# A change to a kernel

A Trainium2 kernel in raw Bass. Each change is traced through the code before it is run; then its result is given, and at the end why.

## The inputs

From the reference program:

~~~python
kernel_name = 'mk_adj_resnorm_d2_adj_r2_a623fd'
_drawn_inputs = setup_inputs
def setup_inputs(seed: int=0):
    np.random.seed(seed)
    _w = jnp.asarray
    def _rec_inputs():
        import jax
        import jax.numpy as jnp
        _gk = jax.random.key(seed)
        x = -0.000929 + 1 * jax.random.normal(jax.random.fold_in(_gk, 1), (8192, 64), jnp.float32)
        _a = jax.random.bernoulli(jax.random.fold_in(_gk, 2), 0.000488281, (8192, 8192))
        _a = jnp.logical_or(_a, jnp.swapaxes(_a, -1, -2))
        _a = jnp.logical_or(_a, jnp.eye(8192, dtype=bool))
        _af = _a.astype(jnp.float32)
        adj = _af
        return (x, adj)
    x, adj = _rec_inputs()
    def _L0_gnn_setup():
        import jax, jax.numpy as jnp
        import numpy as np
        N, D_IN, D_OUT = (8192, 64, 64)
        AVG_DEG = 32.0
        L2_EPS = 1e-12
        key = jax.random.key(seed)
        kx, ka, kw, kb = jax.random.split(key, 4)
        X = jax.random.normal(kx, (N, D_IN), dtype=jnp.float32)
        adj = (jax.random.uniform(ka, (N, N)) < AVG_DEG / N).astype(jnp.float32)
        bound = 1.0 / np.sqrt(2 * D_IN)
        W = jax.random.uniform(kw, (2 * D_IN, D_OUT), dtype=jnp.float32, minval=-bound, maxval=bound)
        b = jax.random.uniform(kb, (D_OUT,), dtype=jnp.float32, minval=-bound, maxval=bound)
        return {'X': X, 'adj': adj, 'W': W, 'b': b}
    _L0_gnn_all = _L0_gnn_setup()
    _L0_gnn_in = {k: v for k, v in _L0_gnn_all.items() if k in ('W', 'b')}
    del _L0_gnn_all
    def _L1_gnn_setup():
        import jax, jax.numpy as jnp
        import numpy as np
        N = 8192
        F = 64
        O = 64
        key = jax.random.key(seed)
        k1, k2, k3 = jax.random.split(key, 3)
        features = jax.random.normal(k1, (N, F), dtype=jnp.float32)
        adj = jax.random.uniform(k2, (N, N), dtype=jnp.float32)
        W = jax.random.normal(k3, (O, 2 * F), dtype=jnp.float32)
        return {'features': features, 'adj': adj, 'W': W}
    _L1_gnn_all = _L1_gnn_setup()
    _L1_gnn_in = {k: v for k, v in _L1_gnn_all.items() if k in ('W',)}
    del _L1_gnn_all
    return {'x': x, 'adj': adj, 'L0_gnn_W': _L0_gnn_in['W'], 'L0_gnn_b': _L0_gnn_in['b'], 'L1_gnn_W': _L1_gnn_in['W']}
def setup_inputs(seed=0):
    import zlib
    import numpy as np
    out = dict(_drawn_inputs(seed))
    spreads = {}
    factors = {'L0_gnn_b': 2.874}
    for name, (base, spread) in spreads.items():
        noise = np.random.default_rng([zlib.crc32(name.encode()), seed]).standard_normal(out[name].shape)
        drawn = base * np.exp(spread * noise) if base else spread * noise
        out[name] = jnp.asarray(drawn.astype(out[name].dtype))
    for name, factor in factors.items():
        out[name] = (out[name] * factor).astype(out[name].dtype)
    return out
~~~

## The kernel

This version passes the check below. Parts that the changes do not touch are left out, as marked.

~~~python
from contextlib import ExitStack
import concourse.bass as bass
from concourse import mybir
F32 = mybir.dt.float32
F16 = mybir.dt.float16
BF16 = mybir.dt.bfloat16
FP8 = mybir.dt.float8e4
U8 = mybir.dt.uint8
U16 = mybir.dt.uint16
U32 = mybir.dt.uint32
I32 = mybir.dt.int32
ALU = mybir.AluOpType
ACT = mybir.ActivationFunctionType
AX_X = mybir.AxisListType.X
N = 8192
F = 64
P = 128
NB = N // P
CH = 2048
NC = N // CH
CB = CH // P
R = 6
BR = 4
NE = NB // BR
START = [0, 12, 20, 28, 36, 44, 52]
LAG = 4
NQ = len(START)
W = 8
HP = 2 * F
XW = HP + 1
GW = HP + XW
PK = P // 8
PKW = PK // 4
TG = 8
NV = NB // TG
VR = 6
LATE = 5
BIT4 = 0x40404040
EPS = 1e-5
YS = 2.0 ** 11
GS = 2.0 ** 7
CS = 2 * YS
YSQ_MAX, YSQ_MIN = 1000.0 * YS * YS, 2.0 ** -14 * YS * YS
W_MAX = 7.9
ROUND = 8388608.0
def low(q):
    return max(0, START[q] - LAG)
def seg(slot):
    return max(q for q in range(NQ) if START[q] <= slot)
def row_seg(n):
    return seg(min(n + 1, NB - 1))
TAIL = low(NQ - 1)
WIDTH = [W] * (NQ - 1) + [NB - TAIL]
ROWS = [START[s + 1] - 1 for s in range(NQ - 1)] + [NB]
BASE = [sum(ROWS[t] * WIDTH[t] * PKW for t in range(s)) for s in range(NQ + 1)]
def piece(slot):
    q = seg(slot)
    end = START[q + 1] if q + 1 < NQ else NB
    j, steps = slot - START[q], end - START[q]
    return j * ROWS[q - 1] // steps, (j + 1) * ROWS[q - 1] // steps
PIECE = max(piece(n)[1] - piece(n)[0] for n in range(START[1], NB))
def turn(slot):
    return slot - START[1]
class Links:
    def __init__(self, eng, sem):
        self.eng, self.sem, self.n = eng, sem, 0
    def __call__(self, ins):
        self.n += 1
        ins.then_inc(self.sem, 1)
        self.eng.wait_ge(self.sem, self.n)
class LoopLinks:
    def __init__(self, eng, sem, settle, base):
        self.eng, self.sem, self.settle, self.base, self.n = eng, sem, settle, base, 0
    def __call__(self, ins):
        self.n += 1
        ins.then_inc(self.sem, 1)
        value = self.base + self.n
        if not isinstance(value, int):
            self.eng.compute_val(value)
            self.settle(self.eng)
        self.eng.wait_ge(self.sem, value)
    def at(self, base):
        self.base, self.n = base, 0
def gnn_kernel(nc, x, adj, w0, b0, w1, out):
    ctx = ExitStack()
    with ctx:
        def sb(name, shape, dt):
            return ctx.enter_context(nc.sbuf_tensor(name, shape, dt))
        def ps(name, shape, dt):
            return ctx.enter_context(nc.psum_tensor(name, shape, dt))
        def sem(name):
            return ctx.enter_context(nc.semaphore(name))
        a_in = sb("a_in", [P, R, CH], F32)
        e8 = sb("e8", [P, NC, CH], FP8)
        pk = sb("pk", [P, 2, NB * PK], U8)
        t_sb = sb("t_sb", [P, 2, NB, P], FP8)
# ... lines 97 to 127 left out
        scratch = store[:, BASE[NQ] - CB * F:BASE[NQ]].bitcast(F32).rearrange("p (b f) -> p b f", f=F)
        v_sb = a_in[:, :, :].rearrange("p c i -> p (c i)").bitcast(FP8).rearrange(
            "p (s b i) -> p s b i", s=VR, i=P)
        o_sb = e8[:, :, :].rearrange("p c i -> p (c i)").bitcast(F32).rearrange("p (s k f) -> p s k f", s=4, f=F)
        sqf = t_sb[:, 0, :, :].rearrange("p b i -> p (b i)").bitcast(F32).rearrange("p (s k f) -> p s k f", s=4, f=F)
        p_ps = ps("p_ps", [P, 2, 512], F32)
# ... lines 134 to 143 left out
        y_ps = [z_ps[:, :, :], u_banks[:, 1, :, :]]
        s_in = [sem(f"s_in{i}") for i in range(R)]
        s_x = [sem(f"s_x{q}") for q in range(NC)]
        s_w = sem("s_w")
# ... lines 148 to 157 left out
        s_ylo = sem("s_ylo")
        s_e = sem("s_e")
        s_half = sem("s_half")
        s_pps = sem("s_pps")
        s_pk = sem("s_pk")
        s_store = sem("s_store")
# ... lines 164 to 197 left out
        def words(ap):
            return ap.rearrange("p b i -> p (b i)").bitcast(U32).rearrange("p (b w) -> p b w", w=P // 4)
        pk_w = pk[:, :, :].rearrange("p s i -> p (s i)").bitcast(U32).rearrange("p (s w) -> p s w", s=2)
        def stored(s, row, rows):
            w = WIDTH[s] * PKW
            return store[:, BASE[s] + row * w:BASE[s] + (row + rows) * w]
        def lows(n):
            return low(row_seg(n))
        def batch_at(n, k):
            if n == BR + 1 + k:
                return 0
            return n // BR - 1 if n % BR == k and n // BR > 1 else None
        def quarters(n, c):
            if n < 2 or n == 2 and c == 0:
                return []
            if n < LATE:
                return [(n - 2, c - 1) if c else (n - 3, 3)]
            if n == LATE and c:
                return [(n - 2, 2 * c - 2), (n - 2, 2 * c - 1)] if c < 3 else [(n - 1, i) for i in range(3)]
            if n == LATE:
                return [(n - 3, 3)]
            return [(n - 1, c - 1) if c else (n - 2, 3)]
        def taken(n):
            if n < 3:
                return []
            return [n - 3] if n <= LATE else [n - 3, n - 2] if n == LATE + 1 else [n - 2]
# ... lines 224 to 234 left out
        GQ = NB // BR
# ... lines 236 to 252 left out
        def count(eng, value):
            if not isinstance(value, int):
                eng.compute_val(value)
            return value
        def settle(eng):
            eng.wait_ge(s_const, 1)
        def if_bad(eng, general):
            eng.wait_ge(s_flag, 1)
            verdict = eng.value_load(bad_i[0:1, 0:1], min_val=0, max_val=P)
            with eng.If(verdict != 0):
                for i in range(4):
                    eng.wait_ge(s_out[i], 16 * NV // 4)
                general()
        block = ctx.enter_context(nc.Block())
        @block.sync
        def _(sp):
            for n in range(NB):
                for c in range(NC):
                    t = n * NC + c
                    if t >= R:
                        sp.wait_ge(s_e, t - R + 1)
                        sp.wait_ge(s_half, t - R + 1)
                    sp.dma_start(a_in[:, t % R, :], adj_v[n, :, c * CH:(c + 1) * CH]).then_inc(s_in[t % R], 16)
            for g in range(NV):
                sp.wait_ge(s_o, g + 1)
# ... lines 278 to 280 left out
            def general_sp():
# ... lines 282 to 285 left out
                for layer in range(2):
                    with sp.Fori(0, NB) as n:
                        for c in range(NC):
                            sp.wait_ge(g_tps, n * GQ + (layer * NB * GQ + 1))
                            sp.dma_start(a_in[:, c, :], adj_v[bass.ds(n, 1), :, c * CH:(c + 1) * CH]
                                         .rearrange("a p c -> (a p) c")).then_inc(g_in[c], 16)
                with sp.Fori(0, NE) as e:
# ... lines 293 to 298 left out
        def _(pe):
            def pack_chunk(n, c):
                pe.wait_ge(s_e, n * NC + c + 1)
                if c % 2 == 0 and n:
                    pe.wait_ge(s_pk, (n - 1) * 2 + c // 2 + 1)
                for b in range(CB):
                    at = ((c % 2) * CB + b) * PK
                    last = nc.tensor.matmul(p_ps[:, c // 2, at:at + PK], e8[:, c, b * P:(b + 1) * P],
                                            pow_bf[:, :], start=True, stop=True)
                last.then_inc(s_pps, 1)
            def sum_quarter(n, i):
                if i == 0:
# ... lines 311 to 315 left out
                for b in range(i * CB, (i + 1) * CB):
                    at = 0 if b < lows(n) else HP
                    last = nc.tensor.matmul(s_ps[:, n % 2, at:GW], t_sb[:, n % 2, b, :], yg[:, b, at:GW],
                                            start=(b == 0), stop=False)
                if i == 3:
                    last = nc.tensor.matmul(s_ps[:, n % 2, HP:GW], id8[:, :], yg[:, n, HP:GW],
                                            start=False, stop=True)
                    last.then_inc(s_sum, 1)
            def catch_up(n, part):
# ... lines 325 to 336 left out
            def transpose_x(g):
                pe.wait_ge(s_x[g * NC // NE], 16)
                if g >= 2:
                    pe.wait_ge((s_xt, s_xtd)[g % 2], g // 2)
                for k in range(BR):
                    last = nc.tensor.transpose(xt_ps[g % 2][0:F, k, :], x_sb[:, g * BR + k, :], ident[:, :])
                last.then_inc(s_xtps, 1)
            def dense_x(g):
                pe.wait_ge((s_xt, s_xtd)[g % 2], g // 2 + 1)
                if g >= 2:
                    pe.wait_ge(s_ylo, g - 1)
                for k in range(BR):
                    last = nc.tensor.matmul(y_ps[g % 2][:, k, :], x_t[:, g % 2, k, :], wy_sb[:, :],
                                            start=True, stop=True)
                last.then_inc(s_yps, 1)
            def dense_products(src, w, bias):
                for k in range(BR):
                    last = nc.tensor.matmul(z_flat[:, k * F:(k + 1) * F], src[:, k, :], w[:, :],
                                            start=True, stop=not bias)
                    if bias:
                        last = nc.tensor.matmul(z_flat[:, k * F:(k + 1) * F], ones_f[0:1, :], b0_sb[0:1, :],
                                                start=False, stop=True)
                return last
            def transpose_h(e):
                pe.wait_ge(s_hn, e + 1)
                if e:
                    pe.wait_ge(s_ht, e)
                for k in range(BR):
                    last = nc.tensor.transpose(c_ps[0:F, k, :], y_sb[:, k, :], ident[:, :])
                last.then_inc(s_htps, 1)
            def dense_h(e):
                pe.wait_ge(s_ht, e + 1)
                if e == 0:
                    pe.wait_ge(s_w2, 1)
                else:
                    pe.wait_ge(s_acc, e)
                for k in range(BR):
                    last = nc.tensor.matmul(z_ps[:, k, :], h_t[:, k, :], w2_sb[:, :], start=True, stop=True)
                last.then_inc(s_gps, 1)
            def tail_sums(j):
                pe.wait_ge(s_v, j + 1)
                if j >= 3:
                    pe.wait_ge(s_vadd, j - 2)
                at = TAIL + (j // NV) * W
                for r in range(TG):
                    for b in range(W):
                        last = nc.tensor.matmul(v_ps[j % 3][:, r, :], v_sb[:, j % VR, r * W + b, :],
                                                yg[:, at + b, 0:HP], start=(b == 0), stop=(b == W - 1))
                last.then_inc(s_vps, 1)
            def general_pe():
                for t in (g_tps, g_use, g_catps):
                    pe.sem_inc(t, 1)
                for layer in range(2):
                    w, bias = ((w0_sb, True), (w1_sb, False))[layer]
                    def transpose_group(n, g):
                        if g % (GQ // NC) == 0:
                            pe.wait_ge(g_in[g * NC // GQ], n * 16 + (layer * NB + 1) * 16)
                        if g >= 2:
                            pe.wait_ge(g_tsb, n * GQ + (layer * NB * GQ + g))
                        for b in range(BR):
                            col = (g * BR + b) * P
                            last = nc.tensor.transpose(tf_ps[g % 2][:, b, :],
                                                       a_in[:, col // CH, col % CH:col % CH + P], ident[:, :])
                        last.then_inc(g_tps, 1)
                    pe.wait_ge(g_ready, layer * NE + 1)
# ... lines 402 to 433 left out
            for n in range(1, NB):
                begins, last_q = n == START[seg(n)], (low(seg(n)) - 1) // CB
                for c in range(NC):
                    pack_chunk(n, c)
                    if n in (1, 2):
                        for g in range(((n - 1) * NC + c) * 2, ((n - 1) * NC + c) * 2 + 2):
# ... lines 440 to 443 left out
                            dense_x(g)
                    if c == 1 and batch_at(n, 3) is not None:
                        transpose_h(batch_at(n, 3))
                    if c == 2 and batch_at(n, 3) is not None:
                        dense_h(batch_at(n, 3))
                    if begins and c == min(last_q, 1) + 1:
                        pe.wait_ge(s_glo, low(seg(n)) // BR)
# ... lines 451 to 479 left out
        def _(act):
# ... lines 481 to 484 left out
            act.dma_start(wy_sb[F:F + 1, 0:F], b0.unsqueeze(0)).then_inc(s_w, 16)
            halves = [a_in[:, i, :].bitcast(U16).rearrange("p (b two) -> p b two", two=2)[:, :, 1]
                      for i in range(R)]
            def sum_codes(n, c):
                t = n * NC + c
                act.wait_ge(s_in[t % R], 16 * (t // R + 1))
                if t >= 2:
                    act.wait_ge(s_half, t - 1)
                nc.scalar.activation(junk[:, t % 2, :], halves[t % R], ACT.Copy, scale=1.0 / 128,
                                     accum_out=half_sum[:, n, c:c + 1]).then_inc(s_half, 1)
            def take_packed(n, h):
                act.wait_ge(s_pps, n * NC + 2 * h + 2)
                if n >= 2:
                    act.wait_ge(s_t, n - 1)
                    act.wait_ge(s_store, n - 1)
                nc.scalar.copy(pk[:, n % 2, h * 512:(h + 1) * 512], p_ps[:, h, :]).then_inc(s_pk, 1)
            def take_sums(n):
                e, k = n // BR, n % BR
                act.wait_ge(s_sum, n + 1)
                if k == 0 and e >= 2:
                    act.wait_ge(s_acc, e - 1)
                    act.wait_ge(s_dcol, e - 1)
                at = 0 if lows(n) else HP
                nc.scalar.copy(agg[:, e % 2, k, at:GW], s_ps[:, n % 2, at:GW]).then_inc(s_agg, 1)
            def take_h(e):
                act.wait_ge(s_htps, e + 1)
                if e:
                    act.wait_ge(s_gps, e)
                nc.scalar.copy(h_t[:, :, :].rearrange("p k i -> p (k i)"),
                               c_ps[0:F, :, :].rearrange("p k i -> p (k i)")).then_inc(s_ht, 1)
            def take_g(e):
                act.wait_ge(s_gps, e + 1)
                nc.scalar.copy(g_hi[:, e * BR:(e + 1) * BR, :], z_ps[:, :, 0:F]).then_inc(s_ghi, 1)
            def take_xt(g):
                act.wait_ge(s_xtps, g + 1)
                if g >= 2:
                    act.wait_ge(s_yps, g - 1)
                else:
                    act.wait_ge(s_wy, 1)
                nc.scalar.copy(x_t[0:F, g % 2, :, :], xt_ps[g % 2][0:F, :, :]).then_inc(s_xt, 1)
            def take_y(g):
                act.wait_ge(s_yps, g + 1)
                nc.scalar.copy(y_hi[:, g * BR:(g + 1) * BR, :], y_ps[g % 2][:, :, F:2 * F]).then_inc(s_yhi, 1)
            def take_xs(part):
                for g in (2 * part, 2 * part + 1):
                    if g == 0:
                        take_xt(0)
                    if g % 2 and g + 1 < NE:
                        take_xt(g + 1)
                    take_y(g)
            def squares(g):
                act.wait_ge(s_vadd, NV + g + 1)
                if g >= 4:
                    act.wait_ge(s_fvar, g - 3)
                nc.scalar.activation(sqf[:, g % 4, :, :], acc[:, g * TG:(g + 1) * TG, :], ACT.Square
                                     ).then_inc(s_sq, 1)
            def finish(g):
                act.wait_ge(s_froot, g + 1)
                if g >= 4:
                    act.wait_ge(s_out[g % 4], 16)
                for k in range(TG):
                    n = g * TG + k
                    last = nc.scalar.activation(o_sb[:, g % 4, k, :], acc[:, n, :], ACT.Copy,
                                                scale=fvar[:, 1, n:n + 1])
                last.then_inc(s_o, 1)
            def general_act():
                act.sem_inc(g_tsb, 1)
                for layer in range(2):
                    with act.Fori(0, NB) as n:
                        for g in range(GQ):
                            act.wait_ge(g_tps, n * GQ + (layer * NB * GQ + g + 2))
                            if g >= 2:
                                act.wait_ge(g_use, n * GQ + (layer * NB * GQ + g))
                            else:
                                act.wait_ge(g_use, n * GQ + (layer * NB * GQ + 1))
                            nc.scalar.copy(g_t[:, g % 2, :, :], tf_ps[g % 2]).then_inc(g_tsb, 1)
                    with act.Fori(0, NE) as e:
                        b = e + layer * NE
                        act.wait_ge(g_catps, b + 2)
                        nc.scalar.copy(cat_t[:, :, :], c_ps[:, :, :]).then_inc(g_catt, 1)
                        act.wait_ge(g_zps, b + 1)
                        nc.scalar.activation(r_sb[:, :, :].rearrange("p k i -> p (k i)"), z_flat[:, 0:BR * F],
                                             ACT.Copy if layer else ACT.Relu).then_inc(g_z, 1)
            for n in range(NB):
                if n == 1:
                    act.wait_ge(s_w1t, 1)
                    nc.scalar.copy(w1_sb[:, :], c_ps[:, 0, 0:F])
                    nc.scalar.copy(w2_sb[:, 0:F], c_ps[0:F, 2, 0:F])
                    nc.scalar.copy(w2_sb[:, F:2 * F], c_ps[0:F, 1, 0:F]).then_inc(s_w1, 1)
                for c in range(NC):
                    sum_codes(n, c)
                    if n in (1, 2):
                        take_xs((n - 1) * NC + c)
                    if c == 0 and n:
                        take_packed(n - 1, 1)
                    if c == 1:
                        for r in taken(n):
                            take_sums(r)
                        if batch_at(n, 3) is not None:
                            take_h(batch_at(n, 3))
                    if c == 2:
                        take_packed(n, 0)
                        if batch_at(n, 3) is not None:
                            take_g(batch_at(n, 3))
            e = NE - 1
            take_packed(NB - 1, 1)
            take_sums(NB - 2)
            take_sums(NB - 1)
            take_h(e)
            take_g(e)
            for g in range(NV + 1):
                if g < NV:
                    squares(g)
                if g:
                    finish(g - 1)
            if_bad(act, general_act)
        @block.vector
        def _(dve):
            link = Links(dve, s_dve)
            bc = lambda t, k: t.unsqueeze(2).to_broadcast([P, k, F])
            dve.wait_ge(s_const, 1)
            link(nc.vector.tensor_copy(pow_f[:, :], ident[:, P - PK:P]))
            for g in range(6, -1, -1):
                link(nc.vector.scalar_tensor_tensor(out=pow_f[:, :], in0=pow_f[:, :], scalar=2.0,
                                                    in1=ident[:, g * PK:(g + 1) * PK], op0=ALU.mult, op1=ALU.add))
            nc.vector.tensor_scalar(id8[:, :], ident[:, :], 2.0, None, ALU.mult, saturate=False)
            nc.vector.tensor_copy(pow_bf[:, :], pow_f[:, :]).then_inc(s_pow, 1)
            link(nc.vector.memset(yg[:, :, 2 * HP:GW], YS))
            link(nc.vector.memset(wy_sb[F:F + 1, F:2 * F], 0.0))
            link(nc.vector.memset(x_t[F:F + 1, :, :, :], 1.0))
            dve.wait_ge(s_w, 80)
            nc.vector.tensor_scalar(wy_sb[0:F, F:2 * F], wy_sb[0:F, F:2 * F], YS, None, ALU.mult).then_inc(s_wy, 1)
            def take_xt(g):
                dve.wait_ge(s_xtps, g + 1)
                if g >= 2:
                    dve.wait_ge(s_yps, g - 1)
                nc.vector.tensor_copy(x_t[0:F, g % 2, :, :], xt_ps[g % 2][0:F, :, :]).then_inc(s_xtd, 1)
            def split_y(part):
                for g in (2 * part, 2 * part + 1):
                    if g % 2 == 0:
                        take_xt(g + 1)
                    rows = slice(g * BR, (g + 1) * BR)
                    dve.wait_ge(s_yhi, g + 1)
                    nc.vector.tensor_copy(acc[:, rows, :], y_ps[g % 2][:, :, 0:F])
                    nc.vector.tensor_tensor(y_lo[:, rows, :], y_ps[g % 2][:, :, F:2 * F], y_hi[:, rows, :],
                                            ALU.subtract).then_inc(s_ylo, 1)
            def guard_y(q):
                cols = slice(q * CB, (q + 1) * CB)
                link(nc.vector.tensor_tensor(scratch, y_hi[:, cols, :], y_hi[:, cols, :], ALU.mult))
                link(nc.vector.tensor_reduce(ysq[:, cols], scratch, AX_X, ALU.add))
            def centre_w(w, rows, one):
                if one:
                    link(nc.vector.tensor_tensor(w[0:F, :], w[0:F, :], ident[0:F, 0:F], ALU.add))
                link(nc.vector.tensor_reduce(small[0:rows, 0, 0:1], w, AX_X, ALU.add))
                link(nc.vector.tensor_scalar(small[0:rows, 0, 0:1], small[0:rows, 0, 0:1], 1.0 / F, None, ALU.mult))
                link(nc.vector.tensor_tensor(w, w, small[0:rows, 0, 0:1].to_broadcast([rows, F]), ALU.subtract))
            def weights():
                dve.wait_ge(s_w1, 1)
                centre_w(w1_sb[:, :], P, True)
                centre_w(w2_sb[:, 0:F], F, False)
                centre_w(w2_sb[:, F:2 * F], F, True)
                link(nc.vector.memset(bad[:, 1:2], 0.0))
                link(nc.vector.tensor_tensor(q_sb[0:F, 0, :], w2_sb[:, 0:F], w2_sb[:, 0:F], ALU.mult))
                link(nc.vector.tensor_reduce(bad[0:F, 1:2], q_sb[0:F, 0, :], AX_X, ALU.max))
                link(nc.vector.tensor_scalar(w2_sb[:, 0:F], w2_sb[:, 0:F], GS, None, ALU.mult))
                nc.vector.tensor_scalar(w2_sb[:, F:2 * F], w2_sb[:, F:2 * F], 2 * GS / CS, None,
                                        ALU.mult).then_inc(s_w2, 1)
            def compare(n, c):
                t = n * NC + c
                dve.wait_ge(s_in[t % R], 16 * (t // R + 1))
                if t >= NC:
                    dve.wait_ge(s_pps, t - NC + 1)
                nc.vector.tensor_scalar(e8[:, c, :], a_in[:, t % R, :], 1.0, None, ALU.is_equal,
                                        saturate=False).then_inc(s_e, 1)
            def unpack_planes(plane, src):
                for g in range(8):
                    op, by = (ALU.logical_shift_left, 6 - g) if g < 7 else (ALU.logical_shift_right, 1)
                    ins = nc.vector.tensor_scalar(plane(g), src, by, BIT4, op, ALU.bitwise_and)
                return ins
            def unpack(n):
                dve.wait_ge(s_pk, n * 2 + 2)
                if n >= 2:
                    dve.wait_ge(s_sum, n - 1)
                dst = words(t_sb[:, n % 2, :, :])
                unpack_planes(lambda g: dst[:, :, g * PKW:(g + 1) * PKW],
                              pk_w[:, n % 2, :].rearrange("p (b w) -> p b w", w=PKW)).then_inc(s_t, 1)
            def unpack_piece(n):
                q, (r0, r1) = seg(n), piece(n)
                dve.wait_ge(s_store, r1)
                if turn(n):
                    dve.wait_ge(s_ups, turn(n))
                dst = words(u_sb[:, 0:(r1 - r0) * W, :])
                unpack_planes(lambda g: dst[:, :, g * PKW:(g + 1) * PKW],
                              stored(q - 1, r0, r1 - r0).rearrange("p (b w) -> p b w", w=PKW)).then_inc(s_u, 1)
            def add_piece(n):
                r0, r1 = piece(n)
                dve.wait_ge(s_ups, turn(n) + 1)
                dve.wait_ge(s_acc, (r1 - 1) // BR + 1)
                if turn(n):
                    dve.wait_ge(s_uadd, turn(n))
                rows = acc[:, r0:r1, :]
                link(nc.vector.tensor_tensor(rows, u_rows[:, 0:r1 - r0, 0:F], rows, ALU.add))
                nc.vector.tensor_tensor(rows, u_rows[:, 0:r1 - r0, F:HP], rows, ALU.add).then_inc(s_uadd, 1)
            def layer1(e):
                rows = slice(e * BR, (e + 1) * BR)
                dve.wait_ge(s_agg, (e + 1) * BR)
                par = e % 2
                link(nc.vector.reciprocal(small[:, 0, :], agg[:, par, :, 2 * HP:GW].rearrange("p k o -> p (k o)")))
                link(nc.vector.tensor_tensor(s_sb[:, :, :], agg[:, par, :, HP:HP + F], agg[:, par, :, HP + F:2 * HP],
                                             ALU.add))
                for k in range(BR):
                    ins = nc.vector.scalar_tensor_tensor(out=r_sb[:, k, :], in0=s_sb[:, k, :],
                                                         scalar=small[:, 0, k:k + 1], in1=acc[:, e * BR + k, :],
                                                         op0=ALU.mult, op1=ALU.add)
                link(ins)
                link(nc.vector.tensor_scalar(r_sb[:, :, :], r_sb[:, :, :], 0.0, None, ALU.max))
                for k in range(BR):
                    ins = nc.vector.scalar_tensor_tensor(out=q_sb[:, k, :], in0=r_sb[:, k, :], scalar=1.0,
                                                         in1=r_sb[:, k, :], op0=ALU.mult, op1=ALU.mult,
                                                         accum_out=small[:, 1, k:k + 1])
                link(ins)
                nc.vector.tensor_scalar(small[:, 1, :], small[:, 1, :], 1e-24, None, ALU.max).then_inc(s_var, 1)
            def residual(e):
                dve.wait_ge(s_root, e * 2 + 1)
                if e:
                    dve.wait_ge(s_htps, e)
                for k in range(BR):
                    ins = nc.vector.scalar_tensor_tensor(out=y_sb[:, k, :], in0=r_sb[:, k, :],
                                                         scalar=small[:, 2, k:k + 1], in1=x_sb[:, e * BR + k, :],
                                                         op0=ALU.mult, op1=ALU.add, accum_out=small[:, 3, k:k + 1])
                link(ins)
                link(nc.vector.tensor_scalar(small[:, 4, :], small[:, 3, :], 1.0 / F, None, ALU.mult))
                for k in range(BR):
                    ins = nc.vector.scalar_tensor_tensor(out=q_sb[:, k, :], in0=y_sb[:, k, :],
                                                         scalar=small[:, 4, k:k + 1], in1=y_sb[:, k, :],
                                                         op0=ALU.subtract, op1=ALU.mult,
                                                         accum_out=small[:, 5, k:k + 1])
                link(ins)
                nc.vector.tensor_scalar(small[:, 5, :], small[:, 5, :], 1.0 / F, EPS, ALU.mult,
                                        ALU.add).then_inc(s_var, 1)
            def normalise(e):
                dve.wait_ge(s_root, e * 2 + 2)
                for k in range(BR):
                    ins = nc.vector.tensor_scalar(y_sb[:, k, :], y_sb[:, k, :], small[:, 4, k:k + 1],
                                                  small[:, 6, k:k + 1], ALU.subtract, ALU.mult)
                ins.then_inc(s_hn, 1)
            def low_part(e):
                rows = slice(e * BR, (e + 1) * BR)
                dve.wait_ge(s_ghi, e + 1)
                nc.vector.tensor_tensor(g_lo[:, rows, :], z_ps[:, :, 0:F], g_hi[:, rows, :],
                                        ALU.subtract).then_inc(s_glo, 1)
            def begin_acc(e):
                par = e % 2
                known = [k for k in range(BR) if lows(e * BR + k)]
                if known:
                    ks = slice(known[0], BR)
                    link(nc.vector.tensor_tensor(s_sb[:, ks, :], agg[:, par, ks, 0:F], agg[:, par, ks, F:HP], ALU.add))
                for k in range(BR):
                    n = e * BR + k
                    if k in known:
                        ins = nc.vector.scalar_tensor_tensor(out=acc[:, n, :], in0=z_ps[:, k, F:2 * F],
                                                             scalar=agg[:, par, k, 2 * HP:GW], in1=s_sb[:, k, :],
                                                             op0=ALU.mult, op1=ALU.add)
                    else:
                        ins = nc.vector.tensor_scalar(acc[:, n, :], z_ps[:, k, F:2 * F], agg[:, par, k, 2 * HP:GW], None,
                                                      ALU.mult)
                ins.then_inc(s_acc, 1)
            def unpack_tail(j):
                g, i = j % NV, j // NV
                if j >= VR:
                    dve.wait_ge(s_vps, j - VR + 1)
                dst = v_sb[:, j % VR, :, :].rearrange("p b i -> p (b i)").bitcast(U32).rearrange(
                    "p (r b w) -> p r b w", r=TG, w=P // 4)
                src = stored(NQ - 1, g * TG, TG).rearrange("p (r b w) -> p r b w", r=TG, w=PKW)
                unpack_planes(lambda t: dst[:, :, :, t * PKW:(t + 1) * PKW],
                              src[:, :, i * W:(i + 1) * W, :]).then_inc(s_v, 1)
            def add_tail(j):
                dve.wait_ge(s_vps, j + 1)
                if j >= NV:
                    dve.wait_ge(s_vadd, j)
                rows = acc[:, (j % NV) * TG:(j % NV + 1) * TG, :]
                link(nc.vector.tensor_tensor(rows, v_ps[j % 3][:, :, 0:F], rows, ALU.add))
                nc.vector.tensor_tensor(rows, v_ps[j % 3][:, :, F:HP], rows, ALU.add).then_inc(s_vadd, 1)
            def variance(g):
                rows = slice(g * TG, (g + 1) * TG)
                dve.wait_ge(s_sq, g + 1)
                link(nc.vector.tensor_reduce(fvar[:, 1, rows], sqf[:, g % 4, :, :], AX_X, ALU.add))
                nc.vector.scalar_tensor_tensor(out=fvar[:, 1, rows], in0=fvar[:, 1, rows], scalar=1.0 / F,
                                               in1=fvar[:, 0, rows], op0=ALU.mult, op1=ALU.add).then_inc(s_fvar, 1)
            def verdict():
                dve.wait_ge(s_half, NB * NC)
                tmp = u_sb[:, :, :].rearrange("p b i -> p (b i)").bitcast(F32)
                r_hs, sums, want = tmp[:, 0:NB * NC], tmp[:, NB * NC:NB * NC + NB], tmp[:, NB * NC + NB:NB * NC + 2 * NB]
                link(nc.vector.tensor_scalar(r_hs, hs_flat, ROUND, None, ALU.add))
                link(nc.vector.tensor_scalar(r_hs, r_hs, ROUND, None, ALU.subtract))
                link(nc.vector.tensor_tensor(r_hs, r_hs, hs_flat, ALU.not_equal))
                link(nc.vector.tensor_reduce(bad[:, 0:1], r_hs, AX_X, ALU.max))
                link(nc.vector.tensor_reduce(sums, half_sum[:, :, :], AX_X, ALU.add))
                link(nc.vector.tensor_scalar(want, dcol[:, :], 1.0 / CS, -1.0, ALU.mult, ALU.add))
                link(nc.vector.scalar_tensor_tensor(out=sums, in0=want, scalar=127.0, in1=sums, op0=ALU.mult,
                                                    op1=ALU.not_equal))
                link(nc.vector.tensor_reduce(bad[:, 2:3], sums, AX_X, ALU.max))
                link(nc.vector.tensor_scalar(sums, ysq[:, :], YSQ_MAX, None, ALU.is_gt))
                link(nc.vector.tensor_scalar(want, ysq[:, :], YSQ_MIN, None, ALU.is_lt))
                link(nc.vector.tensor_tensor(sums, sums, want, ALU.max))
                link(nc.vector.tensor_reduce(bad[:, 3:4], sums, AX_X, ALU.max))
                link(nc.vector.tensor_scalar(bad[:, 1:2], bad[:, 1:2], W_MAX * W_MAX, None, ALU.is_gt))
                link(nc.vector.tensor_reduce(sums[:, 0:1], bad[:, :], AX_X, ALU.max))
                nc.vector.tensor_copy(bad[:, 0:1], sums[:, 0:1]).then_inc(s_bad, 1)
            for n in range(NB):
                compare(n, 0)
                if n in (1, 2):
                    split_y((n - 1) * NC)
                if batch_at(n, 3) is not None:
                    normalise(batch_at(n, 3))
                compare(n, 1)
                if n in (1, 2):
                    split_y((n - 1) * NC + 1)
                if n:
                    unpack(n - 1)
                if n > START[1]:
                    add_piece(n - 1)
                if batch_at(n, 2) is not None:
                    residual(batch_at(n, 2))
                compare(n, 2)
                if n in (1, 2):
                    split_y((n - 1) * NC + 2)
                if n >= START[1]:
                    unpack_piece(n)
                if batch_at(n, 1) is not None:
                    layer1(batch_at(n, 1))
                compare(n, 3)
                if n in (1, 2):
                    split_y((n - 1) * NC + 3)
                if n == 3:
                    weights()
                if 4 <= n < 8:
                    guard_y(n - 4)
                if batch_at(n, 3) is not None:
                    low_part(batch_at(n, 3))
                    begin_acc(batch_at(n, 3))
            e = NE - 1
            unpack(NB - 1)
            add_piece(NB - 1)
            dve.wait_ge(s_half, NB * NC)
            dve.wait_ge(s_e, NB * NC)
            dve.wait_ge(s_store, NB)
            unpack_tail(0)
            unpack_tail(1)
            layer1(e)
            unpack_tail(2)
            residual(e)
            add_tail(0)
            normalise(e)
            unpack_tail(3)
            add_tail(1)
            unpack_tail(4)
            add_tail(2)
            unpack_tail(5)
            low_part(e)
            begin_acc(e)
            add_tail(3)
            unpack_tail(6)
            add_tail(4)
            unpack_tail(7)
            add_tail(5)
            unpack_tail(8)
            add_tail(6)
            unpack_tail(9)
            dve.wait_ge(s_acc, NE)
            dve.wait_ge(s_dcol, NE)
            add_tail(7)
            link(nc.vector.tensor_scalar(fvar[:, 0, :], dcol[:, :], 2 * GS / CS, None, ALU.mult))
            link(nc.vector.scalar_tensor_tensor(out=fvar[:, 0, :], in0=fvar[:, 0, :], scalar=EPS, in1=fvar[:, 0, :],
                                                op0=ALU.mult, op1=ALU.mult))
            unpack_tail(10)
            unpack_tail(11)
            verdict()
            for g in range(NV):
                add_tail(NV + g)
                if g + 12 < 2 * NV:
                    unpack_tail(g + 12)
                if g:
                    variance(g - 1)
            variance(NV - 1)
            dve.wait_ge(s_badps, 1)
            nc.vector.tensor_copy(bad_i[0:1, 0:1], c_ps[0:1, 0, 0:1]).then_inc(s_flag, 1)
            def general_dve():
                MEAN1, FINISH1, FINISH2 = 5, 9, 5
                gl = LoopLinks(dve, s_dve, settle, link.n)
                gb = link.n
                sm = g_small
                def mean1_steps(total, deg, rows, scale):
                    gl(nc.vector.tensor_scalar(degp1[:, bass.ds(rows, BR)], deg, scale, 1.0, ALU.mult, ALU.add))
                    gl(nc.vector.reciprocal(rdeg2[:, bass.ds(rows, BR)], degp1[:, bass.ds(rows, BR)]))
                    gl(nc.vector.tensor_scalar(sm[:, 1, :], degp1[:, bass.ds(rows, BR)], 1.0, None, ALU.max))
                    gl(nc.vector.reciprocal(sm[:, 2, :], sm[:, 1, :]))
                    gl(nc.vector.scalar_tensor_tensor(out=nsum[:, :, :], in0=total, scalar=scale,
                                                      in1=cat[:, :, 0:F], op0=ALU.mult, op1=ALU.add))
                    return nc.vector.tensor_tensor(cat[:, :, F:2 * F], nsum[:, :, :], bc(sm[:, 2, :], BR), ALU.mult)
                def centre(src):
                    gl(nc.vector.tensor_reduce(sm[:, 5, :], src, AX_X, ALU.add))
                    gl(nc.vector.tensor_scalar(sm[:, 5, :], sm[:, 5, :], 1.0 / F, None, ALU.mult))
                    gl(nc.vector.tensor_tensor(y_sb[:, :, :], src, bc(sm[:, 5, :], BR), ALU.subtract))
                def variances(y):
                    gl(nc.vector.tensor_tensor(q_sb[:, :, :], y, y, ALU.mult))
                    gl(nc.vector.tensor_reduce(sm[:, 6, :], q_sb[:, :, :], AX_X, ALU.add))
                    nc.vector.tensor_scalar(sm[:, 6, :], sm[:, 6, :], 1.0 / F, EPS, ALU.mult,
                                            ALU.add).then_inc(g_var, 1)
                dve.sem_inc(g_took, 1)
                dve.wait_ge(g_x, 16 * NC + 16)
                nc.vector.memset(g_feat[:, :, F:F + 1], 1.0).then_inc(g_ready, 1)
                for layer in range(2):
                    with dve.Fori(0, NB) as n:
                        this = count(dve, (n + (layer * NB + 1)) * GQ + 1)
                        settle(dve)
                        dve.wait_ge(g_use, this)
                        nc.vector.tensor_copy(g_agg[:, bass.ds(n, 1), :].rearrange("p a f -> p (a f)"),
                                              s_ps[:, 0, 0:F + 1]).then_inc(g_took, 1)
                    dve.wait_ge(g_took, (layer + 1) * NB + 1)
                    with dve.Fori(0, NE) as e:
                        b = e + layer * NE
                        per = MEAN1 + FINISH1 if layer == 0 else FINISH2
                        gl.at(e * (per + 1) + gb)
                        total = g_agg[:, bass.ds(e * BR, BR), 0:F]
                        deg = g_agg[:, bass.ds(e * BR, BR), F:F + 1].rearrange("p k o -> p (k o)")
                        feat = g_feat[:, bass.ds(e * BR, BR), 0:F]
                        old = count(dve, b + 1)
                        settle(dve)
                        dve.wait_ge(g_catps, old)
                        gl(nc.vector.tensor_copy(cat[:, :, 0:F], feat))
                        if layer == 0:
                            mean1_steps(total, deg, e * BR, 1.0).then_inc(g_cat, 1)
                        else:
                            nc.vector.tensor_tensor(cat[:, :, F:2 * F], total,
                                                    bc(rdeg2[:, bass.ds(e * BR, BR)], BR),
                                                    ALU.mult).then_inc(g_cat, 1)
                        dve.wait_ge(g_z, b + 1)
                        if layer == 0:
                            gl(nc.vector.tensor_tensor(q_sb[:, :, :], r_sb[:, :, :], r_sb[:, :, :], ALU.mult))
                            gl(nc.vector.tensor_reduce(sm[:, 3, :], q_sb[:, :, :], AX_X, ALU.add))
                            nc.vector.tensor_scalar(sm[:, 3, :], sm[:, 3, :], 1e-24, None, ALU.max).then_inc(g_var, 1)
                            dve.wait_ge(g_root, e * 2 + 1)
                            gl(nc.vector.tensor_tensor(y_sb[:, :, :], r_sb[:, :, :], bc(sm[:, 4, :], BR), ALU.mult))
                            gl(nc.vector.tensor_tensor(r_sb[:, :, :], y_sb[:, :, :], cat[:, :, 0:F], ALU.add))
                            centre(r_sb[:, :, :])
                            variances(y_sb[:, :, :])
                            this = count(dve, e * 2 + 2)
                            settle(dve)
                            dve.wait_ge(g_root, this)
                            nc.vector.tensor_tensor(feat, y_sb[:, :, :], bc(sm[:, 7, :], BR),
                                                    ALU.mult).then_inc(g_ready, 1)
                        else:
                            dve.wait_ge(g_out, e * 16 + 16)
                            centre(r_sb[:, :, :])
                            variances(y_sb[:, :, :])
                            dve.wait_ge(g_root, e + (2 * NE + 1))
                            nc.vector.tensor_tensor(o_sb[:, 0, 0:BR, :], y_sb[:, :, :], bc(sm[:, 7, :], BR),
                                                    ALU.mult).then_inc(g_o, 1)
                        assert gl.n == per + 1, gl.n
                    gb += NE * (per + 1)
            if_bad(dve, general_dve)
        @block.gpsimd
        def _(pool):
            link = Links(pool, s_pool)
            link(nc.gpsimd.memset(ident[:, :], 0.0))
            nc.gpsimd.memset(ones_f[:, :], 1.0)
            link(nc.gpsimd.memset(minus_half[:, :], -0.5))
            nc.gpsimd.affine_select(out=ident[:, :], in_=ident[:, :], compare_op=ALU.not_equal, fill=1.0,
                                    base=0, pattern=[[-1, P]], channel_multiplier=1).then_inc(s_const, 1)
            for q in range(NC):
                pool.dma_start(x_sb[:, q * CB:(q + 1) * CB, :], x_v[:, q * CB:(q + 1) * CB, :]).then_inc(s_x[q], 16)
            def root(i, e):
                pool.wait_ge(s_var, e * 2 + i + 1)
                src, dst = ((1, 2), (5, 6))[i]
                nc.gpsimd.tensor_tensor(small[:, dst, :], small[:, src, :], minus_half[:, 0:BR],
                                        ALU.pow).then_inc(s_root, 1)
            def degrees(e):
                pool.wait_ge(s_agg, (e + 1) * BR)
                nc.gpsimd.tensor_copy(dcol[:, e * BR:(e + 1) * BR],
                                      agg[:, e % 2, :, 2 * HP:GW].rearrange("p k o -> p (k o)")).then_inc(s_dcol, 1)
            def keep(n):
                pool.wait_ge(s_pk, n * 2 + 2)
                for s in range(row_seg(n), NQ):
                    at = low(s) * PKW
                    ins = nc.gpsimd.tensor_copy(stored(s, n, 1), pk_w[:, n % 2, at:at + WIDTH[s] * PKW])
                ins.then_inc(s_store, 1)
            def final_root(g):
                pool.wait_ge(s_fvar, g + 1)
                rows = slice(g * TG, (g + 1) * TG)
                nc.gpsimd.tensor_tensor(fvar[:, 1, rows], fvar[:, 1, rows], minus_half[:, :],
                                        ALU.pow).then_inc(s_froot, 1)
            def general_pool():
                def g_root_step(i, value):
                    pool.wait_ge(g_var, value)
                    src, dst = ((3, 4), (6, 7))[i]
                    nc.gpsimd.tensor_tensor(g_small[:, dst, :], g_small[:, src, :], minus_half[:, 0:BR],
                                            ALU.pow).then_inc(g_root, 1)
                with pool.Fori(0, NE) as e:
                    g_root_step(0, e * 2 + 1)
                    g_root_step(1, e * 2 + 2)
                with pool.Fori(0, NE) as e:
                    g_root_step(1, e + (2 * NE + 1))
            for n in range(1, NB):
                if batch_at(n, 1) is not None:
                    degrees(batch_at(n, 1))
                keep(n - 1)
                if batch_at(n, 1) is not None:
                    root(0, batch_at(n, 1))
                if batch_at(n, 2) is not None:
                    root(1, batch_at(n, 2))
            keep(NB - 1)
            degrees(NE - 1)
# ... lines 998 to 1002 left out
def kernel(**inputs):
# ... lines 1004 to 1006 left out
    from concourse.bass_utils import run_bass_kernel_spmd as _run
    nc = _bacc.Bacc("TRN2", target_bir_lowering=False, num_devices=1)
    arrays, args = {}, []
    for name in ("x", "adj", "L0_gnn_W", "L0_gnn_b", "L1_gnn_W"):
        a = _np.ascontiguousarray(inputs[name])
        arrays[f"in_{name}"] = a
        args.append(nc.dram_tensor(f"in_{name}", a.shape, _mybir.dt.from_np(a.dtype), kind="ExternalInput").ap())
    res = nc.dram_tensor("out_h", (N, F), _mybir.dt.float32, kind="ExternalOutput").ap()
# ... lines 1015 to 1018 left out
~~~

## The check

Each version is built for the chip and then run in the instruction-level simulator with its race detector on. The run must end, and the outputs must be finite and agree with the reference within bounds. A version can fail by a data race, a semaphore race, a deadlock, NaN or inf, wrong values, a read of memory that it has not written, or a refusal by the build. The simulator fills memory that was never written with NaN and refuses most reads of bytes that still belong to an earlier tile.

## Change 1, to the kernel above

~~~diff
--- before.py
+++ after.py
@@ -649,13 +649,14 @@
                 link(nc.vector.tensor_scalar(w2_sb[:, 0:F], w2_sb[:, 0:F], GS, None, ALU.mult))
                 nc.vector.tensor_scalar(w2_sb[:, F:2 * F], w2_sb[:, F:2 * F], 2 * GS / CS, None,
                                         ALU.mult).then_inc(s_w2, 1)
-            def compare(n, c):
-                t = n * NC + c
-                dve.wait_ge(s_in[t % R], 16 * (t // R + 1))
+            def compare(n, h):
+                t = n * NC + 2 * h
+                for i in (t, t + 1):
+                    dve.wait_ge(s_in[i % R], 16 * (i // R + 1))
                 if t >= NC:
-                    dve.wait_ge(s_pps, t - NC + 1)
-                nc.vector.tensor_scalar(e8[:, c, :], a_in[:, t % R, :], 1.0, None, ALU.is_equal,
-                                        saturate=False).then_inc(s_e, 1)
+                    dve.wait_ge(s_pps, t + 2 - NC)
+                nc.vector.tensor_scalar(e8[:, 2 * h:2 * h + 2, :], a_in[:, t % R:t % R + 2, :], 1.0, None,
+                                        ALU.is_equal, saturate=False).then_inc(s_e, 2)
             def unpack_planes(plane, src):
                 for g in range(8):
                     op, by = (ALU.logical_shift_left, 6 - g) if g < 7 else (ALU.logical_shift_right, 1)
@@ -792,13 +793,11 @@
                 link(nc.vector.tensor_reduce(sums[:, 0:1], bad[:, :], AX_X, ALU.max))
                 nc.vector.tensor_copy(bad[:, 0:1], sums[:, 0:1]).then_inc(s_bad, 1)
             for n in range(NB):
+                if batch_at(n, 3) is not None:
+                    normalise(batch_at(n, 3))
                 compare(n, 0)
                 if n in (1, 2):
                     split_y((n - 1) * NC)
-                if batch_at(n, 3) is not None:
-                    normalise(batch_at(n, 3))
-                compare(n, 1)
-                if n in (1, 2):
                     split_y((n - 1) * NC + 1)
                 if n:
                     unpack(n - 1)
@@ -806,15 +805,13 @@
                     add_piece(n - 1)
                 if batch_at(n, 2) is not None:
                     residual(batch_at(n, 2))
-                compare(n, 2)
-                if n in (1, 2):
-                    split_y((n - 1) * NC + 2)
                 if n >= START[1]:
                     unpack_piece(n)
                 if batch_at(n, 1) is not None:
                     layer1(batch_at(n, 1))
-                compare(n, 3)
+                compare(n, 1)
                 if n in (1, 2):
+                    split_y((n - 1) * NC + 2)
                     split_y((n - 1) * NC + 3)
                 if n == 3:
                     weights()
~~~

### Trace

1. The diff, in order.
- `compare(n, c)` becomes `compare(n, h)`. It touches `e8` chunks 2h and 2h+1, two `a_in` slots, two `s_in` semaphores, a wait on `s_pps`, and `s_e` raised by 2.
- `normalise(batch_at(n, 3))` moves in front of `compare(n, 0)`. It touches `y_sb`, `small`, `s_root` and `s_hn`.
- The old `compare(n, 1)` goes, so `split_y` parts 0 and 1 of rows 1 and 2 follow each other.
- The old `compare(n, 2)` goes. `unpack_piece(n)` and `layer1` now precede the second compare of the row, and `split_y` parts 2 and 3 follow it.

2. Slots and shapes. t = 4n + 2h is even and R = 6, so t % R is 0, 2 or 4, and `a_in[:, t % R:t % R + 2, :]` never runs past slot 5. Row 0 uses slots 0,1 and 2,3; row 1 uses 4,5 and 0,1; row 63 (t = 252, 254) uses 0,1 and 2,3. Source and destination are both [128, 2, 2048], fp32 SBUF to fp8 SBUF, in one `tensor_scalar` with one tensor input. Nothing changes in operand kind, and no buffer grows.

3. Is every input byte landed? `for i in (t, t + 1)` waits `s_in[i % R]` at 16 * (i // R + 1). For t = 4: `s_in[4]` and `s_in[5]` at 16. For t = 6: `s_in[0]` and `s_in[1]` at 32. For t = 252: 16 * 43 on slots 0 and 1. Each slot has its own semaphore, and the next load into a slot is issued only after `sp.wait_ge(s_e, t - R + 1)` and the `s_half` wait, so only one load per semaphore is in flight. The full count therefore means that all the data landed.

4. Is `e8` free when overwritten? `pack_chunk(n - 1, 2h + 1)` raises `s_pps` to 4(n-1) + 2h + 2, which equals t + 2 - NC. For n = 1, h = 0: wait 2, after chunks (0,0) and (0,1). For h = 1: wait 4. For n = 63, h = 1: 252. The Trainium skill states that matmuls start and complete in program order, so the increment on the chunk's last matmul covers all reads. Rows with t < 4 are the first writes.

5. Do readers of `s_e` see too much or too little? PE waits `n * NC + c + 1`; chunks 0 and 1 of row 1 need 5 and 6, both met when the value goes 4 to 6. The value appears when the instruction that wrote both chunks completes. SP for load t = 6 needs 1 and gets 2; the slot was read by the same finished instruction. The total is 64 * 2 * 2 = 256, which meets `dve.wait_ge(s_e, NB * NC)` before `v_sb` reuses `a_in`. Only this engine raises `s_e`, so no second increment can satisfy a wait.

6. Is an increment of 2 legal? The Trainium skill's overview lists compute semaphores as incremented by 1, next to DMA's 16. That leaves some doubt whether the builder takes 2 on a compute instruction; no printed line asserts against it. This is a residual risk rather than a demonstrated refusal.

7. Does waiting for two loads stall the ring? `compare(n, 0)` needs load 4n + 1, which needs `s_e` ≥ 4n - 4 (already 4n) and `s_half` ≥ 4n - 4, that is ScalarE through (n-2, 3). `compare(n, 1)` needs load 4n + 3: `s_half` ≥ 4n - 2, through (n-1, 1). Neither needs ScalarE work that waits on this compare. Old `compare(n, 3)` waited on the same load, at nearly the same place.

8. `normalise` earlier: can `s_root` ≥ 2e + 2 come before `compare(n, 0)`? Take n = 11, e = 1. `residual(1)` ran at row 10. Pool's `root(1, 1)` is in its trip 10, after `keep(9)`, which needs `s_pk` ≥ 20, from `take_packed(9, 1)` in ScalarE row 10, c = 0. That needs `s_pps` ≥ 40, all of row 9. No link in that chain needs row 11. For e = 0 the rows are 8 and 7; for e = 14, rows 63 and 62. The reads of `small` are covered by `s_root`, and `y_sb` by the `s_var` on which the root depended. The next reader, `transpose_h`, still waits `s_hn`.

9. `split_y` in rows 1 and 2. Row 1: `split_y(0)` and `split_y(1)` handle groups 0..3. PE produces groups 0,1 after `pack_chunk(1, 0)` and 2,3 after `pack_chunk(1, 1)`; both need `s_e` ≤ 6, now available. ScalarE's `take_xs(1)` follows `sum_codes(1, 1)`, whose load 5 has no wait. `dense_x(2)` waits `s_ylo` ≥ 1, given in `split_y(0)`. Parts 2 and 3 come after `s_e` = 8, so PE's chunks 2 and 3 pass. `dense_x(6)` needs `s_ylo` ≥ 5, from part 2. `unpack(0)` needs `s_pk` ≥ 2, from `take_packed(0, 1)` in ScalarE row 1 after `take_xs(0)`. The chain closes. The transposes between (lines 440 to 443) are left out; part 1 preceded the old `compare(1, 2)` as well, so its inputs could not depend on chunk 2.

10. Could `layer1`, now before chunk 2 of the row, need PE work behind chunk 2? n = 9, e = 1: `s_agg` ≥ 8 needs `take_sums(7)`, in ScalarE row 9, c = 1, needing `s_sum` ≥ 8. `quarters(9, 0)` gives (7, 3), so PE does it in the c = 0 body, which needs only chunk 0. For n = 6, e = 0: `s_agg` ≥ 4 needs row 3; `quarters(5, 2)` gives (3, 2), (3, 3), in the previous row. Then `taken(6)` copies rows 3 and 4. For n = 61, row 59's last quarter is in PE row 61, c = 0. Its `s_acc` and `s_dcol` waits apply only to k = 0. No cycle.

11. `unpack_piece(n)` before chunk 2. n = 13: `s_ups` ≥ 1, which `add_piece(12)` has already waited for in the same trip; `s_store` ≥ r1 = 2 is old. `add_piece` also stood before old `compare(n, 2)`, so PE must finish that catch-up with chunks 0 and 1 alone, and both are provided. `catch_up` and `sum_quarter` are partly left out; making `s_u` available before chunk 2 cannot withhold it from a reader.

12. Tail of a row: `low_part(e)` needs `s_ghi`, hence `dense_h` after `pack_chunk(n, 2)`. `compare(n, 1)` precedes it, so `s_e` ≥ 4n + 3 holds. `transpose_h` at c = 1 needs `s_hn`, given at the row's start. At begins rows, n = 12 waits `s_glo` ≥ 2, from row 11; n = 28 waits 6, from row 27.

13. Weighing. The riskiest new access is the double-width overwrite of `e8`, closed by `dve.wait_ge(s_pps, t + 2 - NC)`. The riskiest order is `layer1` ahead of chunks 2 and 3, closed by the last quarter falling in the c = 0 body. What remains open is the increment of 2 and the omitted PE lines. The forecast is that the version passes.

Verdict before the run: it passes the check (chance of passing: 87 in 100).

### Result

The version passed the check. It also gave the right result on a Trainium2 chip.

## Why change 1 passed

A near version deadlocked:

~~~text
DeadlockException: Deadlock detected!
simulate(): machine quiescent with 22 timeline(s) still parked — deadlock:
  core 0 I-1016: parked on SemWait { wait: SyncWait { sync_type: semaphore, id: 122, ant_name: Some("s_e"), wait_mode: sem_ge_imm, wait_value: Some(5), wait_reg: None }, receive_overhead_ns: 12 }
  core 0 I-13258: parked on SemWait { wait: SyncWait { sync_type: semaphore, id: 117, ant_name: Some("s_xtps"), wait_mode: sem_ge_imm, wait_value: Some(1), wait_reg: None }, receive_overhead_ns: 4 }
[cut]
~~~

From that version to this one:

~~~diff
--- before.py
+++ after.py
@@ -794,10 +794,9 @@
                 nc.vector.tensor_copy(bad[:, 0:1], sums[:, 0:1]).then_inc(s_bad, 1)
             for n in range(NB):
-                if n in (1, 2):
-                    split_y((n - 1) * NC)
                 if batch_at(n, 3) is not None:
                     normalise(batch_at(n, 3))
                 compare(n, 0)
                 if n in (1, 2):
+                    split_y((n - 1) * NC)
                     split_y((n - 1) * NC + 1)
                 if n:
@@ -807,6 +806,4 @@
                 if batch_at(n, 2) is not None:
                     residual(batch_at(n, 2))
-                if n in (1, 2):
-                    split_y((n - 1) * NC + 2)
                 if n >= START[1]:
                     unpack_piece(n)
@@ -815,4 +812,5 @@
                 compare(n, 1)
                 if n in (1, 2):
+                    split_y((n - 1) * NC + 2)
                     split_y((n - 1) * NC + 3)
                 if n == 3:
~~~

The easiest break is moving `split_y` against `compare` in rows 1 and 2. Each `split_y` part waits on PE work that follows the `pack_chunk` of the same trip, and `pack_chunk` opens with `pe.wait_ge(s_e, n * NC + c + 1)`.

The near version called `split_y((n - 1) * NC)` before `compare(n, 0)`. At n = 1, `s_e` stood at 4 after row 0. PE's chunk 0 of row 1 needs 5. The vector engine sits in `split_y(0)`, likely at its `take_xt(1)`, which needs `s_xtps` at 2.

The message shows a wait for `s_e` 5 and one for `s_xtps` 1, the value ScalarE's `take_xt(0)` asks for. The message does not name the engines. SP's load 10 also waits for 5, so the first may be SP or PE; both starve on the same missing compare.

In the passing version `compare(n, 0)` comes first, with `.then_inc(s_e, 2)`: 6 at n = 1, enough for chunks 0 and 1 and so for parts 0 and 1. Part 2 moved behind `compare(n, 1)` likewise: group 4's `dense_x` follows `pack_chunk(1, 2)`, which needs 7, while only 6 was available. That second hang was not run on its own.

The deciding rule comes from the code: a wait on an in-order queue must not precede the increment its producer needs.

The trace in hindsight. Step 9 decided it: both groups of chunks 0 and 1 need `s_e` of at most 6, and parts 2 and 3 come after 8. It traced row 1 only, and leaned on left-out lines for the transposes; the argument that part 1 already preceded the old chunk-2 compare covers that, and the near run's unmet `s_xtps` 1 agrees that no transpose ran before chunk 0. Steps 10 and 11 also rest partly on left-out PE code. The result settles step 6: the build, the simulator and a chip run all accepted `.then_inc(s_e, 2)` on this vector instruction, though the Trainium skill lists compute increments as 1. Step 13 named the `e8` overwrite and `layer1` as riskiest; the near run points to `split_y` instead.

To carry over. When compares that feed another engine are merged and moved, work out for each wait left ahead of a compare whether its producer first needs that compare's increment, with the semaphore's value at the first trip.
